# A change to a kernel

A Trainium2 kernel in raw Bass. Each change is traced through the code before it is run; then its result is given, and at the end why.

## The inputs

The reference program's inputs, by name, type and shape:

~~~text
x: float32 [6250, 128]
src: int32 [100000]
dst: int32 [100000]
edge_attr_32: float32 [100000, 32]
edge_weight: float32 [100000]
L0_gnn_W1: float32 [128, 128]
L0_gnn_b1: float32 [128]
L0_gnn_W2: float32 [128, 1]
L0_gnn_b2: float32 [1]
L0_gnn_W4: float32 [128, 128]
L0_gnn_b4: float32 [128]
L1_gnn_W0: float32 [128, 128]
L1_gnn_b0: float32 [128]
L1_gnn_W1: float32 [128, 128]
L1_gnn_b1: float32 [128]
L1_gnn_attention: float32 [2, 4, 32]
L1_gnn_scale: float32 [2, 4, 32]
L1_gnn_offset: float32 [2, 4, 32]
L2_gnn_Wq: float32 [128, 128]
L2_gnn_bq: float32 [128]
L2_gnn_Wk: float32 [128, 128]
L2_gnn_bk: float32 [128]
L2_gnn_Wv: float32 [128, 128]
L2_gnn_bv: float32 [128]
L2_gnn_We: float32 [32, 8]
L2_gnn_be: float32 [8]
L2_gnn_Wo: float32 [128, 128]
L2_gnn_bo: float32 [128]
L2_gnn_ln1_g: float32 [128]
L2_gnn_ln1_b: float32 [128]
L2_gnn_W1: float32 [128, 512]
L2_gnn_b1: float32 [512]
L2_gnn_W2: float32 [512, 128]
L2_gnn_b2: float32 [128]
L2_gnn_ln2_g: float32 [128]
L2_gnn_ln2_b: float32 [128]
L3_gnn_W1: float32 [128, 128]
L3_gnn_a_src1: float32 [4, 32]
L3_gnn_a_dst1: float32 [4, 32]
L3_gnn_b1: float32 [128]
L3_gnn_W2: float32 [128, 128]
L3_gnn_a_src2: float32 [4, 32]
L3_gnn_a_dst2: float32 [4, 32]
L3_gnn_b2: float32 [128]
~~~

## The kernel

This version passes the check below. Parts that the changes do not touch are left out, as marked.

~~~python
import concourse.bass as bass
from concourse import mybir
from contextlib import ExitStack
F32 = mybir.dt.float32
I32 = mybir.dt.int32
BF16 = mybir.dt.bfloat16
ALU = mybir.AluOpType
ACT = mybir.ActivationFunctionType
AX = mybir.AxisListType
N = 6250
E = 100000
D = 128
P = 128
CH = 784
EP = P * CH
B = 14
NG = CH // B
IT = NG // 2
# ... lines 19 to 24 left out
BIG = 1e30
# ... lines 26 to 28 left out
ROW = 132
ITEM = 138
TURN = {0: 0, 2: 1, 3: 2, 4: 3}
HEADS = [1, 4, 8, 4, 4]
HD1 = [129, 33, 17, 33, 33]
FW = [h * d for h, d in zip(HEADS, HD1)]
GW = [256, 136, 264, 136, 136]
VO = [128, 0, 128, 0, 0]
SW = [129, 136, 144, 136, 136]
ZW = [ROW, ROW, ROW, 4, 4]
GMAX, SMAX = max(GW), max(SW)
# ... lines 40 to 44 left out
    def __init__(self, sem, start=0):
        self.sem, self.count = sem, start
    def add(self, by=1):
# ... lines 48 to 50 left out
def build(nc, a, out):
    with ExitStack() as ctx:
        def sb(name, shape, dt=F32):
            return ctx.enter_context(nc.sbuf_tensor(name, shape, dt))
        def sem(name):
            return ctx.enter_context(nc.semaphore(name))
# ... lines 57 to 60 left out
        spread_wide = dram("spread_wide", [EP, ROW])
# ... lines 62 to 69 left out
        by_src = dram("by_src", [EP, ITEM])
        rows = sb("rows", [P, 2 * B * GMAX])
        dstf = sb("dstf", [P, 2, B, ROW])
        sums = sb("sums", [P, 2 * B * SMAX])
# ... lines 74 to 87 left out
        ident = sb("ident", [P, P])
        ones = sb("ones", [P, P])
# ... lines 90 to 98 left out
        b2b = sb("b2b", [P, 1])
        b1c = sb("b1c", [P, 4])
        eps = sb("eps", [P, 2])
        attr = sb("attr", [P, 2, B * 32])
# ... lines 103 to 108 stand in the diff
        mx = sb("mx", [P, 8 * (B + 1)])
        df = sb("df", [P, 8 * (B + 1)])
        ex = sb("ex", [P, 8 * (B + 1)])
        wt = sb("wt", [P, 2, B])
# ... lines 113 to 116 left out
        fixr = sb("fixr", [P, SMAX])
        fixm = sb("fixm", [P, 4, 8])
        fixk = sb("fixk", [P, 16])
        zrow = sb("zrow", [P, ROW])
        chunkf = sb("chunkf", [P, 2])
        firstk = sb("firstk", [P, 1])
        stage = rows[:, 0:KB * GMAX]
        nrows = [sums[:, k * KB * SMAX:(k + 1) * KB * SMAX] for k in range(NS)]
        o = KB * GMAX
        xT = rows[:, o:o + KB * P]
        t1 = rows[:, o + KB * P:o + 2 * KB * P].rearrange("p (b d) -> p b d", d=P)
        t2 = rows[:, o + 2 * KB * P:o + 3 * KB * P].rearrange("p (b d) -> p b d", d=P)
        o += 3 * KB * P
        zsts = [rows[:, o + k * KB * ROW:o + (k + 1) * KB * ROW] for k in range(ZS)]
        slim_at = KB * 136
        x1s = [t2, rows[:, o:o + KB * P].rearrange("p (b d) -> p b d", d=P)]
        yq = rows[:, o + KB * P:o + 2 * KB * P].rearrange("p (b d) -> p b d", d=P)
        dflat = dstf[:, :, :, :].rearrange("p s b d -> p (s b d)")
        hT = dflat[:, 0:4 * KB * P].rearrange("p (c n) -> p c n", c=4)
# ... lines 136 to 150 left out
        numbers_at = 2 * B * ITEM
# ... lines 152 to 165 left out
        highi = dflat[:, 0:CH].bitcast(I32)
        highf = dflat[:, CH:2 * CH]
        lowf = dflat[:, 2 * CH:3 * CH]
        keyf = dflat[:, 3 * CH:4 * CH]
# ... lines 170 to 172 left out
        zeros = sums[:, 0:B * ROW]
        dhotL = [hot_turned(rows, s * ntile // 2, P) for s in range(2)]
        dhotH = [hot_turned(rows, ntile + s * (B * NB // 2), NB) for s in range(2)]
        o = ntile + B * NB
        dlowb = rows[:, o:o + CH // 2].bitcast(BF16)
        dhighb = rows[:, o + CH // 2:o + CH].bitcast(BF16)
        o += CH
        dcnt = rows[:, o:o + NB]
        dincl = rows[:, o + 64:o + 64 + NB]
        begf = rows[:, o + 128:o + 128 + NB]
        dends = rows[:, o + 192:o + 192 + NB]
# ... lines 184 to 190 stand in the diff
        hotH = [hot_turned(rows, 2 * ntile + s * (B * NB // 2), NB) for s in range(2)]
        o = 2 * ntile + B * NB
        picked = rows[:, o:o + B * NB].rearrange("p (b w) -> p b w", w=NB)
        o += B * NB
        lows = [msg[:, 0:ntile].rearrange("p (b c) -> p b c", c=P), rows[:, o:o + ntile].rearrange("p (b c) -> p b c", c=P)]
        hotT = [sums[:, s * ntile:(s + 1) * ntile].rearrange("p (b w) -> p b w", b=B) for s in range(2)]
# ... lines 197 to 204 stand in the diff
        psT = psA[:, 2048:3072]
        psX = psA[:, 3072:4096]
        msgp = psA[:, 0:B * max(FW)]
        gated = psA[:, 2 * D:(B + 2) * D]
        exq = psA[:, B * max(FW):B * max(FW) + 8 * (B + 1)]
        held = psA[:, 2048:2048 + B * D].rearrange("p (b d) -> p b d", d=D)
        heldS = psA[:, 0:B * ROW].rearrange("p (b d) -> p b d", d=ROW)
        seen_at = 2048
        seenf = psA[:, seen_at:seen_at + CH]
        seen = seenf.rearrange("p (w b) -> p w b", b=16)
        earlier = psA[:, seen_at + CH:seen_at + CH + P]
        nodep = psA[:, seen_at + CH + P:seen_at + CH + P + 1]
# ... lines 217 to 223 stand in the diff
        mmO = psMf[:, 0:KB * D].rearrange("p (b d) -> p b d", d=D)
        mmH = psMf[:, 1024:1024 + KB * D].rearrange("p (b d) -> p b d", d=D)
        mmA = psMf[:, 1024 + KB * D:1024 + KB * (D + 8)].rearrange("p (b d) -> p b d", d=8)
        loaded = sem("loaded")
# ... lines 228 to 235 left out
        dbase_sums = sem("dbase_sums")
        attr_ready = sem("attr_ready")
        sort_open = sem("sort_open")
        payload_ready = sem("payload_ready")
# ... lines 240 to 248 stand in the diff
        zero_tile = sem("zero_tile")
        pool_const = sem("pool_const")
        consts = sem("consts")
        ends_ready = sem("ends_ready")
# ... lines 253 to 279 left out
        acc_step = sem("acc_step")
# ... lines 281 to 286 left out
        diag1_ready = sem("diag1_ready")
        diag1_done = sem("diag1_done")
# ... lines 289 to 303 left out
        scores_ready = sem("scores_ready")
        weights_ready = sem("weights_ready")
        sums_ready = sem("sums_ready")
# ... lines 307 to 359 left out
        def _(sp):
# ... lines 361 to 364 left out
            def chunks(tile, name, done):
                flat = a[name]
                for lo, hi in SPLIT:
                    sp.dma_start(tile[lo:hi, 0:CH], flat[lo * CH:hi * CH].rearrange("(p c) -> p c", c=CH)).then_inc(done, 16)
# ... lines 369 to 379 left out
            sp.dma_start(spread_slim.rearrange("(p c) d -> p (c d)", c=CH), sums[:, 0:CH * 4]).then_inc(slim_zeroed, 16)
            sp.dma_start(attr_tail[LASTV:CH, :].rearrange("(p r) d -> p (r d)", p=32), sums[0:32, 0:(CH - LASTV) // 32 * 32]).then_inc(attr_ready, 16)
# ... lines 382 to 388 left out
            low_all = low_rows.rearrange("r c -> (r c)").rearrange("(o n) -> o n", o=1)
            by_chunk = by_src.rearrange("(p c) k -> p c k", c=CH)
            def low_digits(g):
                sp.wait_ge(built, g + 1)
# ... lines 393 to 403 stand in the diff
                at = bass.ds(g * (B * 32), B * 32)
                for lo, hi in SPLIT:
                    sp.dma_start(attr[lo:hi, s, :], a["edge_attr_32"][lo * CH:hi * CH, :].rearrange("(p c) d -> p (c d)", c=CH)[:, at]).then_inc(attr_landed[s], 16)
                sp.dma_start(attr[P - 1:P, s, :], attr_tail.rearrange("(p c) d -> p (c d)", p=1)[:, at]).then_inc(attr_landed[s], 16)
            for ph in range(6):
# ... lines 409 to 437 left out
                if ZW[ph] == 4:
                    sp.dma_start(dflat[:, 0:CH * 4], view.rearrange("p c d -> p (c d)")).then_inc(slim_in, 16)
                if ZW[ph] == ROW:
# ... lines 441 to 447 left out
                    sp.wait_ge(ends1_copied, 1)
                    sp.dma_start(ends_src.rearrange("(b p) o -> b (p o)", p=P), endT).then_inc(ends1_saved, 16)
                if ph == 1:
                    for s in range(2):
# ... lines 452 to 465 stand in the diff
            pool.memset(dsti, N).then_inc(zero_tile, 1)
            pool.wait_ge(zero_tile, 1)
            pool.memset(src[:, :], N).then_inc(zero_tile, 1)
# ... lines 469 to 473 left out
            pool.memset(ident[:, :], 0.0).then_inc(pool_const, 1)
            pool.memset(ones[:, :], 1.0).then_inc(pool_const, 1)
            pool.iota(coli, pattern=[[1, P]], base=0, channel_multiplier=0).then_inc(pool_const, 1)
            pool.iota(fixi[:, 0:2], pattern=[[0, 2]], base=CH, channel_multiplier=CH).then_inc(pool_const, 1)
            pool.memset(sums[:, :], 0.0).then_inc(zeros_ready, 1)
            pool.wait_ge(pool_const, 5)
            pool.affine_select(out=ident[:, :], in_=ident[:, :], compare_op=ALU.not_equal, fill=1.0, base=0,
                               pattern=[[-1, P]], channel_multiplier=1).then_inc(pool_const, 1)
            pool.affine_select(out=tmpm, in_=ones[:, :], compare_op=ALU.is_gt, fill=0.0, base=0,
                               pattern=[[1, P]], channel_multiplier=-1).then_inc(pool_const, 1)
            pool.affine_select(out=tmp2, in_=ones[:, :], compare_op=ALU.is_gt, fill=0.0, base=0,
# ... lines 485 to 509 left out
            for ph in range(6):
# ... lines 511 to 534 left out
                if ph == 1:
                    scatter_edges()
                    pool.wait_ge(firstsrc_ready, 1)
# ... lines 538 to 546 stand in the diff
                        for s in range(2):
                            g = it * 2 + s
                            pool.wait_ge(idx_staged, g + (1 + TURN[ph] * (NG + 2)))
                            pool.wait_ge(rows_used, g + (1 + TURN[ph] * NG))
                            for j in range(B):
                                at = (s * B + j) * GW[ph]
                                pool.indirect_dma_start(rows[:, at:at + GW[ph]], None, table[ph][:, :],
                                                        bass.IndirectOffsetOnAxis(ap=idx[:, s, j:j + 1], axis=0)).then_inc(rows_landed[s], 16)
                    for s in range(2):
                        pool.wait_ge(sums_saved[s], 16 + 16 * IT * (TURN[ph] + 1))
                    pool.wait_ge(fix1_ready, 1)
                k = 2 if ph == 1 else 1
                pool.indirect_dma_start(fixr[:, 0:SW[ph]], None, states[ph][:, :],
                                        bass.IndirectOffsetOnAxis(ap=fixi[:, k:k + 1], axis=0)).then_inc(fix_in, 16)
                pool.wait_ge(fix_ready, ph + 1)
                pool.indirect_dma_start(states[ph][:, :], bass.IndirectOffsetOnAxis(ap=fixi[:, k:k + 1], axis=0),
                                        fixr[:, 0:SW[ph]], None).then_inc(fix_out, 16)
                pool.wait_ge(fix_out, 16 * (ph + 1))
        @block.tensor
        def _(pe):
            def turn(blocks, src_of):
                for b in range(blocks):
                    last = pe.transpose(psT[:, b * P:(b + 1) * P], src_of(b), ident[:, :])
# ... lines 570 to 572 left out
            pe.matmul(dcells, ident[:, :], zrow[:, 0:NB], start=True, stop=True)
            pe.matmul(cells, ident[:, :], zrow[:, 0:NB], start=True, stop=True)
# ... lines 575 to 580 left out
            pe.matmul(dcells, ident[:, :], zrow[:, 0:NB], start=False, stop=True, skip_group_check=True).then_inc(dhist_done, 1)
            pe.wait_ge(dbase_asked, 1)
            pe.matmul(psX[:, 0:NB], tmpm, dcnt, start=True, stop=True)
            pe.matmul(psX[:, 64:64 + NB], ones[:, :], dcnt, start=True, stop=True).then_inc(dbase_sums, 1)
            pe.wait_ge(ends_ready, 1)
            pe.transpose(psX[0:NB, 128:128 + P], dends, ident[:, :]).then_inc(endsT_ready, 1)
            pe.wait_ge(loaded, 16 * LOADS)
            def first_digits():
                pe.wait_ge(diag_ready, 1)
                pe.matmul(psX[:, 0:P], ones[:, :], tA, start=True, stop=True)
                pe.matmul(psX[:, P:2 * P], ones[:, :], tB, start=True, stop=True).then_inc(diag_done, 1)
                pe.wait_ge(keys_ready, 1)
                for b in range(7):
                    m = pe.transpose(psT[0:LB, b * P:(b + 1) * P], lowf[:, b * LB:(b + 1) * LB], ident[:, :])
# ... lines 595 to 601 left out
            def source_bases():
                pe.wait_ge(base_asked, 1)
                pe.matmul(psX[:, 256:256 + NB], tmpm, cnt, start=True, stop=True)
                pe.matmul(psX[:, 320:320 + NB], ones[:, :], cnt, start=True, stop=True).then_inc(base_sums, 1)
                pe.wait_ge(ends1_ready, 1)
                pe.transpose(psT[0:NB, 0:P], endf, ident[:, :]).then_inc(ends1_T, 1)
# ... lines 608 to 612 left out
            def rank_edges():
                pe.wait_ge(built, 3)
                prefixes(0)
                for g in range(NG):
                    s = g % 2
                    pe.wait_ge(cell_ready, g + 1)
                    for lo, hi, at in RANKS:
                        for j in range(lo, hi):
                            t = psA[:, at + (j - lo) * NB:at + (j - lo + 1) * NB]
# ... lines 622 to 630 left out
            for ph in range(5):
# ... lines 632 to 689 left out
                if ph == 0:
                    first_digits()
                    count_sources()
# ... lines 693 to 700 stand in the diff
                            g = it * 2 + s
                            pe.wait_ge(attr_landed[s], it * 48 + 48)
                            pe.wait_ge(attr_copied, g + 1)
                            for q in range(4):
                                w = P if q < 3 else 64
                                m = pe.transpose(psT[0:w, q * P:(q + 1) * P], attr[:, s, q * P:q * P + w], ident[:, :])
# ... lines 707 to 709 left out
                            for q in range(4):
                                w = P if q < 3 else 64
                                m = pe.matmul(psX[:, q * 32:q * 32 + w // 4], attrT[0:w, q * P:(q + 1) * P], Web[0:w, 0:w // 4],
                                              start=True, stop=True)
                            m.then_inc(ebias_done, 1)
                H, F, d1 = HEADS[ph], FW[ph], HD1[ph]
                last = sums[:, (B + B - 1) * SW[ph]:2 * B * SW[ph]]
                pe.wait_ge(sums_ready, NG * (ph + 1))
                if ph == 0:
                    pe.matmul(psX[:, 0:F], chains[0][:, :], last[:, 0:F], start=True, stop=True).then_inc(st_carry, 1)
# ... lines 720 to 722 left out
                for k in range(H // 4):
                    m = pe.matmul(psM[:, k, :], ones[:, :], dflat[:, k * 512:(k + 1) * 512], start=True, stop=True)
                m.then_inc(st_max, 1)
                pe.wait_ge(st_exp, ph)
                for h in range(H):
                    m = pe.transpose(psM[:, 2 + h // 4, h % 4 * P:(h % 4 + 1) * P], dflat[:, 1024 + h * P:1024 + (h + 1) * P], ident[:, :])
                m.then_inc(st_turn, 1)
                pe.wait_ge(st_copy, ph)
                for h in range(H):
                    m = pe.matmul(psX[:, h * d1:(h + 1) * d1], dflat[:, 2048 + h * P:2048 + (h + 1) * P],
                                  last[:, h * d1:(h + 1) * d1], start=True, stop=True)
                m.then_inc(st_carry, 1)
        @block.scalar
        def _(act):
# ... lines 737 to 744 left out
            for k, name in enumerate(BIAS):
                load(bias[:, k, :], a[name].rearrange("(o d) -> o d", o=1).to_broadcast([P, D]))
            load(beb[:, :], a["L2_gnn_be"].rearrange("(o d) -> o d", o=1).to_broadcast([P, 8]))
            load(b2b[:, :], a["L0_gnn_b2"].rearrange("(o d) -> o d", o=1).to_broadcast([P, 1]))
# ... lines 749 to 765 left out
            act.activation(endT, psX[0:NB, 128:128 + P], ACT.Copy).then_inc(ends_copied, 1)
# ... lines 767 to 774 left out
            def payloads():
# ... lines 776 to 778 left out
                for g in range(NG):
# ... lines 780 to 783 left out
                    act.activation(payload[:, s, :, 0:ROW].rearrange("p b (h d) -> p b h d", d=33)[:, :, :, 0:32],
                                   heldS[:, :, 0:D].rearrange("p b (h d) -> p b h d", d=32), ACT.Copy)
                    act.activation(payload[:, s, :, ROW:ROW + 4], heldS[:, :, D:ROW], ACT.Copy).then_inc(held_copied, 1)
                    act.activation(payload[:, s, :, ITEM - 2], ew[:, ce], ACT.Copy)
                    act.activation(payload[:, s, :, ITEM - 1], src[:, ce], ACT.Copy).then_inc(payload_ready, 1)
            def sorted_pass():
                n = 4 * (B + 1)
                def exponentials(g):
# ... lines 792 to 806 stand in the diff
            for ph in range(6):
                def turned():
                    t.add()
# ... lines 810 to 868 left out
                H, d1, F, W = HEADS[ph], HD1[ph], FW[ph], SW[ph]
# ... lines 870 to 878 left out
                for it in range(IT if ph != 1 else 0):
                    for s in range(2):
                        g = it * 2 + s
                        act.wait_ge(scores_ready, g + (1 + ph * NG))
                        if ph == 0:
                            act.activation(ex[:, s * B:(s + 1) * B], ex[:, s * B:(s + 1) * B], ACT.Exp, scale=-1.0, bias=b2b[:, 0:1]).then_inc(gate_ready, 1)
                            act.wait_ge(weights_ready, g + 1)
                            for j in range(B):
                                at = (s * B + j) * GW[0] + D
                                m = act.activation(gated[:, j * D:(j + 1) * D], rows[:, at:at + D], ACT.Copy, scale=wt[:, s, j:j + 1])
# ... lines 889 to 891 left out
                        else:
                            n = H * (B + 1)
                            act.activation(exq[:, 0:n], df[:, 0:n], ACT.Exp).then_inc(weights_ready, 1)
                        act.wait_ge(rows_used, g + (3 + TURN[ph] * NG))
                        act.activation(idx[:, s, :], src[:, bass.ds((g + 2) * B, B)], ACT.Copy).then_inc(idx_staged, 1)
                        act.wait_ge(sums_ready, g + (1 + ph * NG))
                        act.dma_start(states[ph][0:EP, :].rearrange("(p c) w -> p c w", c=CH)[:, bass.ds(g * B, B), :].rearrange("p b w -> p (b w)"),
                                      sums[:, s * B * W:(s + 1) * B * W]).then_inc(sums_saved[s], 16)
# ... lines 900 to 903 left out
                act.activation(dflat[:, 1024:1024 + H * P], dflat[:, 1024:1024 + H * P], ACT.Exp).then_inc(st_exp, 1)
# ... lines 905 to 911 left out
        def _(dve):
            st = Steps(dve_step)
            def link(ins):
                ins.then_inc(dve_step, 1)
                st.add()
                dve.wait_ge(dve_step, st.value())
# ... lines 918 to 924 left out
            def tt(o_, a_, b_, op):
                return dve.tensor_tensor(o_, a_, b_, op)
            def ts(o_, a_, s1, op0, s2=None, op1=None):
                if op1 is None:
                    return dve.tensor_scalar(o_, a_, s1, None, op0)
                return dve.tensor_scalar(o_, a_, s1, s2, op0, op1)
            def cp(o_, a_):
                return dve.tensor_scalar(o_, a_, 1.0, None, ALU.mult)
            def stt(o_, a_, s_, b_, op0, op1):
                return dve.scalar_tensor_tensor(o_, a_, s_, b_, op0, op1)
# ... lines 935 to 942 left out
            dve.memset(sflat[:, 276:280], -BIG).then_inc(consts, 1)
# ... lines 944 to 957 left out
            for g in range(NG):
# ... lines 959 to 961 left out
                tt(dhotH[s], dhighb[:, ce].unsqueeze(1).to_broadcast([P, NB, B]), numbers[:, 0:NB, :], ALU.is_equal).then_inc(dhist_ready, 1)
# ... lines 963 to 988 left out
            def first_edges():
                link(ts(tA, ident[:, :], dstF[:, 0:1], ALU.mult))
                dve.tensor_scalar(tB, ident[:, :], dstF[:, CH - 1:CH], None, ALU.mult).then_inc(diag_ready, 1)
# ... lines 992 to 1007 left out
            def mark_sources(g):
                ce = slice(g * B, (g + 1) * B)
                tt(hotS, lowb[:, ce].unsqueeze(1).to_broadcast([P, P, B]), numbers, ALU.is_equal)
                tt(hotSH, highb[:, ce].unsqueeze(1).to_broadcast([P, NB, B]), numbers[:, 0:NB, :], ALU.is_equal).then_inc(hist_ready, 1)
# ... lines 1012 to 1036 left out
            def build(holds, g):
# ... lines 1038 to 1043 left out
                if g:
                    dve.wait_ge(held_copied, g)
                    dve.wait_ge(dst_landed[s], 16 + 16 * IT + 16 * (g // 2))
# ... lines 1047 to 1052 left out
            def place_edges(holds, g):
# ... lines 1054 to 1068 left out
                cp(place[:, s, :], spot[:, :]).then_inc(place_ready, 1)
                dve.wait_ge(place_ready, g + 1)
            def sort_edges():
                holds = Steps(hold_step, (B - 1) * NG)
                dve.memset(payload[:, :, :, 0:ROW].rearrange("p s b (h d) -> p (s b) h d", d=33)[:, :, :, 32:33], 1.0).then_inc(ones_ready, 1)
                link(dve.memset(seenf, 0.0))
                link(cp(earlier, tmpm))
# ... lines 1076 to 1078 left out
                link(ts(cell[:, :, B], base, 1.0, ALU.mult))
                build(holds, 0)
                dve.wait_ge(zfirst_in, 32)
                dve.wait_ge(dst_landed[0], 16 + 16 * IT)
# ... lines 1083 to 1090 left out
            link(ts(b2b[:, :], b2b[:, :], -1.0, ALU.mult))
# ... lines 1092 to 1104 left out
            def bcol(name):
                return bias[:, bb(name), :].unsqueeze(1).to_broadcast([P, KB, D])
            def h4(ap, h):
                return ap.rearrange("p b (h d) -> p b h d", h=h)
# ... lines 1109 to 1115 left out
            def norm1(t, o_, last=None):
# ... lines 1117 to 1123 left out
                for b in range(KB):
                    m = ts(o_[:, b, :], t[:, b, :], spreadv[:, b, 0:1], ALU.subtract, small[:, 1, b:b + 1], ALU.mult)
# ... lines 1126 to 1129 left out
            def norm(t, tmp, h, o_, last=None):
# ... lines 1131 to 1134 left out
                link(red(sm(0, h), h4(t, h)))
                link(ts(sm(0, h), sm(0, h), 1.0 / n, ALU.mult))
                link(tt(h4(t, h), h4(t, h), sm(0, h).unsqueeze(3).to_broadcast(full), ALU.subtract))
                link(tt(h4(tmp, h), h4(t, h), h4(t, h), ALU.mult))
                ask(red(sm(1, h), h4(tmp, h)))
                link(dve.reciprocal(sm(1, h), sm(1, h)))
                m = tt(h4(o_, h), h4(t, h), sm(1, h).unsqueeze(3).to_broadcast(full), ALU.mult)
# ... lines 1142 to 1145 left out
            def sorted_pass():
                H, d1, F, W = 4, 33, ROW, 136
                n = H * (B + 1)
                e3 = ebuf[:, :].rearrange("p (h c) -> p h c", c=CH)
                fs = Steps(front_step)
                accs = Steps(acc_step, (B - 1) * NG)
                def hb(ap):
                    return ap[:, 0:n].rearrange("p (h b) -> p h b", h=H)
                def front(ins):
                    ins.then_inc(front_step, 1)
# ... lines 1156 to 1278 stand in the diff
                    if ph == 0:
                        for z in zsts:
                            link(dve.memset(z.rearrange("p (b w) -> p b w", w=ROW)[:, :, D:ROW], 0.0))
                    elif ph == 2:
                        link(dve.memset(h4(st4[:, :, D:GW[2]], 8)[:, :, :, 16:17], 1.0))
                    elif ph > 2:
                        link(dve.memset(h4(st4[:, :, 0:132], 4)[:, :, :, 32:33], 1.0))
                if ph > 0:
                    H, d1, F = HEADS[ph - 1], HD1[ph - 1], FW[ph - 1]
                def head(g):
                    dve.wait_ge(nrow_in[g % NS], nrow_at(3, g))
                    R = nrows[g % NS][:, 0:KB * SW[2]].rearrange("p (b w) -> p b w", b=KB)
                    Rh = h4(R[:, :, 0:F], 8)
                    link(ts(sm(2, 8), Rh[:, :, :, 16], 1e-8, ALU.add))
                    link(dve.reciprocal(sm(2, 8), sm(2, 8)))
                    tell(tt(h4(f1, 8), Rh[:, :, :, 0:16], sm(2, 8).unsqueeze(3).to_broadcast([P, KB, 8, 16]), ALU.mult), x)
# ... lines 1295 to 1304 left out
                def outer(g):
# ... lines 1306 to 1316 left out
                def features(g, first=False):
# ... lines 1318 to 1328 left out
                    if ph == 1:
                        link(tt(f1, Xg, R[:, :, D:D + 1].to_broadcast([P, KB, D]), ALU.mult))
                        tell(tt(f1, f1, R[:, :, 0:D], ALU.subtract), usd)
                        link(tt(f2, Ag, indeg[:, grp(g)].unsqueeze(2).to_broadcast([P, KB, D]), ALU.mult))
# ... lines 1333 to 1335 left out
                    if ph == 2:
                        Rh = h4(R[:, :, 0:F], 4)
                        link(ts(sm(2, 4), Rh[:, :, :, 32], 1e-10, ALU.max))
                        link(dve.reciprocal(sm(2, 4), sm(2, 4)))
                        tell(tt(h4(f1, 4), Rh[:, :, :, 0:32], sm(2, 4).unsqueeze(3).to_broadcast([P, KB, 4, 32]), ALU.mult), usd)
# ... lines 1341 to 1344 left out
                        link(stt(f1, f1, 0.5, Xg, ALU.mult, ALU.add))
                        norm(f1, f2, 1, f1, x)
                    if ph in (4, 5):
                        Rh = h4(R[:, :, 0:F], 4)
                        mR = R[:, :, F:F + 4]
# ... lines 1350 to 1353 left out
                        link(tt(small[:, 3, 0:28].rearrange("p (b h) -> p b h", h=4), mR, sm(5, 4), ALU.subtract))
                        ask(tt(small[:, 3, 28:56].rearrange("p (b h) -> p b h", h=4), own, sm(5, 4), ALU.subtract))
# ... lines 1356 to 1358 left out
                        tell(tt(h4(f1, 4), Rh[:, :, :, 0:32], e1.unsqueeze(3).to_broadcast([P, KB, 4, 32]), ALU.mult), usd)
# ... lines 1360 to 1369 left out
                def tables(g):
# ... lines 1371 to 1382 left out
                    scores = mmA if ph == 3 else mm256[:, :, D:D + 8]
# ... lines 1384 to 1452 left out
                H, d1, F, W, V = HEADS[ph], HD1[ph], FW[ph], SW[ph], VO[ph]
                n = H * (B + 1)
                def hb(ap):
                    return ap[:, 0:n].rearrange("p (h b) -> p h b", h=H)
# ... lines 1457 to 1463 left out
                e3 = ebuf[:, :].rearrange("p (h c) -> p h c", c=CH)
                if ph != 1:
                    for s in range(2):
                        dve.wait_ge(sums_saved[s], 16 + 16 * IT * TURN[ph])
# ... lines 1468 to 1489 left out
                def hold(s, j, first=False):
                    prev = held[:, j - 1, :] if j else held[:, B - 1, :]
# ... lines 1492 to 1503 left out
                def turn(it, last):
                    for s in range(2):
# ... lines 1506 to 1508 left out
                        S3 = sums[:, s * B * W:(s + 1) * B * W].rearrange("p (b w) -> p b w", b=B)
                        Sp = sums[:, ((2 - s) * B - 1) * W:(2 - s) * B * W]
                        ce = bass.ds(g * B, B)
                        dve.wait_ge(rows_landed[s], it * (16 * B) + (16 * B + TURN[ph] * IT * 16 * B))
# ... lines 1513 to 1525 left out
                        else:
# ... lines 1527 to 1538 left out
                            def keep_max():
                                dve.wait_ge(sums_saved[s], it * 16 + (16 + 16 * IT * TURN[ph]))
                                link(cp(S3[:, :, F:F + H].rearrange("p b h -> p h b"), hb(mx)[:, :, 1:B + 1]))
# ... lines 1542 to 1546 left out
                            e3x = hb(exq)[:, :, 1:B + 1]
# ... lines 1548 to 1555 left out
                        for j in range(B):
# ... lines 1557 to 1562 left out
                            if j:
                                dve.wait_ge(acc_step, accs.value())
                                prev = S3[:, j - 1, 0:A]
                            else:
                                prev = fixr[:, 0:A] if ph else Sp[:, 0:A]
# ... lines 1568 to 1571 left out
                            else:
                                m.then_inc(sums_ready, 1)
# ... lines 1574 to 1578 left out
                        dve.wait_ge(sums_ready, su.value())
# ... lines 1580 to 1582 left out
                if ph != 1:
                    expect(0, 0)
                    if wide:
                        dve.wait_ge(dst_landed[0], 16 + 16 * IT * ph)
# ... lines 1587 to 1598 left out
                if ph == 0:
                    dve.wait_ge(st_carry, 1)
                    dve.wait_ge(fix_in, 16)
                    dve.tensor_tensor(fixr[:, 0:F], fixr[:, 0:F], psX[:, 0:F], ALU.add).then_inc(fix_ready, 1)
# ... lines 1603 to 1613 left out
                dve.tensor_tensor(vv, vv, fixk[:, 0:H].unsqueeze(2).to_broadcast(three), ALU.subtract).then_inc(st_diff, 1)
# ... lines 1615 to 1617 left out
                dve.tensor_tensor(fixm[:, 1, 0:H], fixk[:, 0:H], fixk[:, 8:8 + H], ALU.subtract).then_inc(fix_pair, 1)
# ... lines 1619 to 1625 left out
                dve.tensor_copy(fixr[:, F:F + H], fixk[:, 8:8 + H]).then_inc(fix_ready, 1)
# ... lines 1627 to 1658 left out
~~~

## The check

Each version is built for the chip and then run in the instruction-level simulator with its race detector on. The run must end, and the outputs must be finite and agree with the reference within bounds. A version can fail by a data race, a semaphore race, a deadlock, NaN or inf, wrong values, a read of memory that it has not written, or a refusal by the build. The simulator fills memory that was never written with NaN and refuses most reads of bytes that still belong to an earlier tile. The race detector takes semaphore waits and drains, with what follows from them, as order. Queue order serves between TensorE's matmuls and transposes, except in the row-tile case below; on another engine it does not order a compute instruction's write after an earlier compute instruction's read, whatever the distance. It also counts as data races, when nothing orders them, two engines on one PSUM bank and 32-partition quadrant, reads included; two matmuls from different row tiles of one tiling mode into one bank and quadrant; and two Pool instructions in which different Q7 cores both read or both write the same 16 partitions, the cores being counted from each operand's start partition. A wait on an engine's compute instruction covers its earlier compute instructions. Most reads of SBUF or PSUM bytes last written under another tensor's name are refused, padding included.

## Change 1, to the kernel above

~~~diff
--- before.py
+++ after.py
@@ -103,6 +103,9 @@
         attrT = sb("attrT", [P, 512])
         idx = sb("idx", [P, 2, B], I32)
         cg = sb("cg", [P, 2, B])
+        cg3 = sb("cg3", [P, 3, B])
+        mx3 = sb("mx3", [P, 3, 4 * (B + 1)])
+        exs = sb("exs", [P, 2, 4 * (B + 1)])
         nf = sb("nf", [P, 8 * (B + 1) + 1])
         sc = sb("sc", [P, 8 * (B + 1)])
         fm = sb("fm", [P, 8 * (B + 1)])
@@ -184,7 +187,9 @@
         dhas = rows[:, o + 256:o + 256 + NB]
         dscr = rows[:, o + 320:o + 320 + NB]
         tA, tB = dflat[:, 0:P], dflat[:, P:2 * P]
-        outer = dflat[:, 512:512 + 2 * ITEM].rearrange("p (e k) -> p e k", k=ITEM)
+        o = (B + 1) * ITEM
+        tA1, tB1 = dflat[:, o:o + P], dflat[:, o + P:o + 2 * P]
+        outer = dflat[:, o + 2 * P:o + 2 * P + 2 * ITEM].rearrange("p (e k) -> p e k", k=ITEM)
         cslast = [outer[:, e, ITEM - 1:ITEM] for e in range(2)]
         hotL = [hot_turned(rows, s * ntile // 2, P) for s in range(2)]
         same = [hot(rows, ntile + s * ntile // 2, P) for s in range(2)]
@@ -197,8 +202,9 @@
         aflat = attr[:, :, :].rearrange("p s k -> p (s k)")
         cell = aflat[:, 0:CH].rearrange("p (w b) -> p w b", b=16)
         payload = ebuf[:, 0:2 * B * ITEM].rearrange("p (s b k) -> p s b k", s=2, b=B)
-        srows = [rows[:, k * (B + 1) * ITEM:(k + 1) * (B + 1) * ITEM].rearrange("p (b k) -> p b k", k=ITEM) for k in range(3)]
-        ssums = [sums[:, 0:B * 136], sums[:, B * 136:2 * B * 136], dflat[:, 1792:1792 + B * 136]]
+        slots = [rows[:, k * (B + 1) * ITEM:(k + 1) * (B + 1) * ITEM] for k in range(3)] + [dflat[:, 0:(B + 1) * ITEM]]
+        srows = [t.rearrange("p (b k) -> p b k", k=ITEM) for t in slots]
+        ssums = [sums[:, s * B * 136:(s + 1) * B * 136] for s in range(2)]
         psA = ctx.enter_context(nc.psum_tensor("psA", [P, 4096], F32))
         psMf = psA[:, 0:2048]
         psM = psMf.rearrange("p (a b) -> p a b", b=512)
@@ -217,7 +223,7 @@
         RANKS = [(0, 10, 3072), (10, B, 3584)]
         cells = psA[:, 3968:3968 + NB]
         dcells = psM[:, 3, 0:NB]
-        exqs = [psA[:, 2560:2560 + 4 * (B + 1)], psA[:, 3584:3584 + 4 * (B + 1)]]
+        exqs = [exs[:, s, :] for s in range(2)]
         w2p = psA[:, 2048 + B * D:2048 + B * D + D]
         mm256 = psMf[:, 0:KB * 256].rearrange("p (b d) -> p b d", d=256)
         mmX = psX[:, 0:KB * D].rearrange("p (b d) -> p b d", d=D)
@@ -240,9 +246,10 @@
         held_copied = sem("held_copied")
         ones_ready = sem("ones_ready")
         keys_in = sem("keys_in")
-        sorted_landed = [sem(f"sorted_landed{k}") for k in range(3)]
-        sorted_used = sem("sorted_used")
-        pass_saved = [sem(f"pass_saved{k}") for k in range(3)]
+        sorted_landed = [sem(f"sorted_landed{k}") for k in range(4)]
+        weighed = sem("weighed")
+        messages_made = sem("messages_made")
+        pass_saved = [sem(f"pass_saved{k}") for k in range(2)]
         front_step = sem("front_step")
         zeroed = sem("zeroed")
         slim_zeroed = sem("slim_zeroed")
@@ -393,11 +400,11 @@
                 sp.dma_start(lows[g % 2].rearrange("p b c -> p (b c)"),
                              low_all[:, g * ntile:(g + 1) * ntile].to_broadcast([P, ntile])).then_inc(low_landed[g % 2], 16)
             def sorted_rows(g):
-                if g >= 3:
-                    sp.wait_ge(sorted_used, g - 2)
+                if g >= 4:
+                    sp.wait_ge(sums_ready, NG + g - 3)
                 lo = g * B - int(g > 0)
-                sp.dma_start(srows[g % 3][:, int(g == 0):B + 1, :].rearrange("p b k -> p (b k)"),
-                             by_chunk[:, lo:(g + 1) * B, :].rearrange("p b k -> p (b k)")).then_inc(sorted_landed[g % 3], 16)
+                sp.dma_start(srows[g % 4][:, int(g == 0):B + 1, :].rearrange("p b k -> p (b k)"),
+                             by_chunk[:, lo:(g + 1) * B, :].rearrange("p b k -> p (b k)")).then_inc(sorted_landed[g % 4], 16)
             def edge_features(g):
                 s = g % 2
                 sp.wait_ge(attr_turned, g + 1)
@@ -452,14 +459,14 @@
                         sp.wait_ge(sort_out[s], 16 * B * IT)
                     sp.dma_start(outer[:, 0, :], by_chunk[:, 0, :]).then_inc(keys_in, 16)
                     sp.dma_start(outer[:, 1, :], by_chunk[:, CH - 1, :]).then_inc(keys_in, 16)
-                    for g in range(3):
+                    for g in range(4):
                         sorted_rows(g)
                     sp.wait_ge(attr_ready, 32)
                     edge_features(0)
                     edge_features(1)
                     for g in range(2, NG):
-                        if g + 1 < NG:
-                            sorted_rows(g + 1)
+                        if g + 2 < NG:
+                            sorted_rows(g + 2)
                         edge_features(g)
         @block.gpsimd
         def _(pool):
@@ -538,9 +545,14 @@
                     pool.wait_ge(ends1_saved, 16)
                     pool.indirect_dma_start(firstk[:, 0:1], None, ends_src[:, :],
                                             bass.IndirectOffsetOnAxis(ap=fixi[:, 2:3], axis=0)).then_inc(first1_end, 16)
+                    for g in range(NG):
+                        pool.wait_ge(weighed, g + 1)
+                        R4 = srows[g % 4][:, 1:B + 1, 0:ROW].rearrange("p b (h d) -> p b h d", h=4)
+                        e3 = exqs[g % 2].rearrange("p (h b) -> p h b", h=4)[:, :, 1:B + 1].rearrange("p h b -> p b h")
+                        pool.tensor_tensor(R4, R4, e3.unsqueeze(3).to_broadcast([P, B, 4, 33]), ALU.mult).then_inc(messages_made, 1)
                     pool.wait_ge(order_ready, 1)
-                    for k in range(3):
-                        pool.wait_ge(pass_saved[k], 16 * -(-(NG - k) // 3))
+                    for s in range(2):
+                        pool.wait_ge(pass_saved[s], 16 * IT)
                 else:
                     pool.wait_ge(tab_saved, 16 * KG * (TURN[ph] + 1))
                     for it in range(IT):
@@ -693,8 +705,8 @@
                 if ph == 1:
                     rank_edges()
                     pe.wait_ge(diag1_ready, 1)
-                    pe.matmul(psX[:, 0:P], ones[:, :], tA, start=True, stop=True)
-                    pe.matmul(psX[:, P:2 * P], ones[:, :], tB, start=True, stop=True).then_inc(diag1_done, 1)
+                    pe.matmul(psX[:, 0:P], ones[:, :], tA1, start=True, stop=True)
+                    pe.matmul(psX[:, P:2 * P], ones[:, :], tB1, start=True, stop=True).then_inc(diag1_done, 1)
                     pe.wait_ge(order_open, 1)
                     for it in range(IT):
                         for s in range(2):
@@ -792,15 +804,16 @@
                     act.wait_ge(scores_ready, NG + g + 1)
                     act.activation(exqs[g % 2], df[:, 0:n], ACT.Exp).then_inc(weights_ready, 1)
                 exponentials(0)
+                exponentials(1)
                 for g in range(NG):
                     act.wait_ge(attr_turned, g + 3)
                     act.activation(attrT[:, 0:3 * P], psT[:, 0:3 * P], ACT.Copy)
                     act.activation(attrT[0:64, 3 * P:4 * P], psT[0:64, 3 * P:4 * P], ACT.Copy).then_inc(attr_copied, 1)
-                    if g < NG - 1:
-                        exponentials(g + 1)
+                    if g < NG - 2:
+                        exponentials(g + 2)
                     act.wait_ge(sums_ready, NG + g + 1)
                     act.dma_start(states[1][0:EP, :].rearrange("(p c) w -> p c w", c=CH)[:, g * B:(g + 1) * B, :].rearrange("p b w -> p (b w)"),
-                                  ssums[g % 3]).then_inc(pass_saved[g % 3], 16)
+                                  ssums[g % 2]).then_inc(pass_saved[g % 2], 16)
             t = Steps(n_t)
             aq = Steps(n_act)
             ff = Steps(n_ff)
@@ -1156,123 +1169,126 @@
                     fs.add()
                 def fronted():
                     dve.wait_ge(front_step, fs.value())
+                def m3(g):
+                    return mx3[:, g % 3, :].rearrange("p (h b) -> p h b", h=H)
                 def chain_flags(g):
-                    R3 = srows[g % 3]
-                    dve.wait_ge(sorted_landed[g % 3], 16 * (g // 3 + 1))
+                    R4 = srows[g % 4]
+                    dve.wait_ge(sorted_landed[g % 4], 16 * (g // 4 + 1))
                     if g:
-                        front(tt(cg[:, g % 2, :], R3[:, 1:B + 1, ITEM - 1], R3[:, 0:B, ITEM - 1], ALU.is_equal))
+                        front(tt(cg3[:, g % 3, :], R4[:, 1:B + 1, ITEM - 1], R4[:, 0:B, ITEM - 1], ALU.is_equal))
                     else:
-                        front(dve.memset(cg[:, 0, 0:1], 0.0))
-                        front(tt(cg[:, 0, 1:B], R3[:, 2:B + 1, ITEM - 1], R3[:, 1:B, ITEM - 1], ALU.is_equal))
+                        front(dve.memset(cg3[:, 0, 0:1], 0.0))
+                        front(tt(cg3[:, 0, 1:B], R4[:, 2:B + 1, ITEM - 1], R4[:, 1:B, ITEM - 1], ALU.is_equal))
                 def chain_costs(g):
                     fronted()
-                    front(ts(hb(nf)[:, :, 1:B + 1], cg[:, g % 2, :].unsqueeze(1).to_broadcast([P, H, B]), -1.0, ALU.add, BIG, ALU.mult))
+                    front(ts(hb(nf)[:, :, 1:B + 1], cg3[:, g % 3, :].unsqueeze(1).to_broadcast([P, H, B]), -1.0, ALU.add, BIG, ALU.mult))
                 def carry_max(g):
-                    front(cp(hb(sc)[:, :, 0], hb(mx)[:, :, B]))
+                    front(cp(hb(sc)[:, :, 0], m3(g - 1)[:, :, B]))
                 def scores(g):
-                    front(cp(hb(sc)[:, :, 1:B + 1], srows[g % 3][:, 1:B + 1, ROW:ROW + 4].rearrange("p b h -> p h b")))
+                    front(cp(hb(sc)[:, :, 1:B + 1], srows[g % 4][:, 1:B + 1, ROW:ROW + 4].rearrange("p b h -> p h b")))
                 def max_so_far(g):
                     fronted()
                     front(dve.tensor_tensor_scan(fm[:, 0:n], nf[:, 0:n], sc[:, 0:n], 0.0, ALU.add, ALU.max))
                 def max_of_all(g):
                     fronted()
-                    front(dve.tensor_tensor_scan(mx[:, 0:n][:, ::-1], nf[:, 1:n + 1][:, ::-1], fm[:, 0:n][:, ::-1], 0.0, ALU.add, ALU.max))
+                    front(dve.tensor_tensor_scan(mx3[:, g % 3, :][:, ::-1], nf[:, 1:n + 1][:, ::-1], fm[:, 0:n][:, ::-1], 0.0, ALU.add, ALU.max))
                 def below_max(g):
                     fronted()
-                    tt(df[:, 0:n], sc[:, 0:n], mx[:, 0:n], ALU.subtract).then_inc(scores_ready, 1)
+                    tt(df[:, 0:n], sc[:, 0:n], mx3[:, g % 3, :], ALU.subtract).then_inc(scores_ready, 1)
                 def keep_max(g):
-                    S3 = ssums[g % 3].rearrange("p (b w) -> p b w", w=W)
-                    if g >= 3:
-                        dve.wait_ge(pass_saved[g % 3], 16 * (g // 3))
-                    front(cp(S3[:, :, F:F + H].rearrange("p b h -> p h b"), hb(mx)[:, :, 1:B + 1]))
+                    S3 = ssums[g % 2].rearrange("p (b w) -> p b w", w=W)
+                    if g >= 2:
+                        dve.wait_ge(pass_saved[g % 2], 16 * (g // 2))
+                    front(cp(S3[:, :, F:F + H].rearrange("p b h -> p h b"), m3(g)[:, :, 1:B + 1]))
                 def weigh(g):
                     e3x = hb(exqs[g % 2])[:, :, 1:B + 1]
                     dve.wait_ge(weights_ready, NG + g + 1)
-                    front(tt(e3x, e3x, srows[g % 3][:, 1:B + 1, ITEM - 2].unsqueeze(1).to_broadcast([P, H, B]), ALU.mult))
-                def messages(g):
-                    eq = hb(exqs[g % 2])
-                    Sp = ssums[(g - 1) % 3][:, (B - 1) * W:B * W]
+                    tt(e3x, e3x, srows[g % 4][:, 1:B + 1, ITEM - 2].unsqueeze(1).to_broadcast([P, H, B]), ALU.mult).then_inc(weighed, 1)
+                def carry_sums(g):
+                    Sp = ssums[1 - g % 2][:, (B - 1) * W:B * W]
+                    dve.wait_ge(weighed, g + 1)
+                    dve.wait_ge(sums_ready, NG + g)
+                    front(tt(fixr[:, 0:F].rearrange("p (h d) -> p h d", h=H), Sp[:, 0:F].rearrange("p (h d) -> p h d", h=H),
+                             hb(exqs[g % 2])[:, :, 0].unsqueeze(2).to_broadcast([P, H, d1]), ALU.mult))
                     fronted()
-                    dve.wait_ge(sums_ready, NG + g)
-                    tt(msgp[:, 0:B * F].rearrange("p (b h d) -> p b h d", b=B, h=H), h4(srows[g % 3][:, 1:B + 1, 0:F], H),
-                       eq[:, :, 1:B + 1].rearrange("p h b -> p b h").unsqueeze(3).to_broadcast([P, B, H, d1]), ALU.mult).then_inc(sorted_used, 1)
-                    front(tt(fixr[:, 0:F].rearrange("p (h d) -> p h d", h=H), Sp[:, 0:F].rearrange("p (h d) -> p h d", h=H),
-                             eq[:, :, 0].unsqueeze(2).to_broadcast([P, H, d1]), ALU.mult))
-                    dve.wait_ge(sorted_used, g + 1)
-                    fronted()
+                    dve.wait_ge(messages_made, g + 1)
                 def add_row(g, j):
-                    S3 = ssums[g % 3].rearrange("p (b w) -> p b w", w=W)
+                    S3 = ssums[g % 2].rearrange("p (b w) -> p b w", w=W)
                     if j:
                         dve.wait_ge(acc_step, accs.value())
                     prev = S3[:, j - 1, 0:F] if j else fixr[:, 0:F]
-                    m = stt(S3[:, j, 0:F], prev, cg[:, g % 2, j:j + 1], msgp[:, j * F:(j + 1) * F], ALU.mult, ALU.add)
+                    m = stt(S3[:, j, 0:F], prev, cg3[:, g % 3, j:j + 1], srows[g % 4][:, j + 1, 0:F], ALU.mult, ALU.add)
                     if j < B - 1:
                         m.then_inc(acc_step, 1)
                         accs.add()
                     else:
                         m.then_inc(sums_ready, 1)
+                def front_of(g):
+                    chain_flags(g)
+                    chain_costs(g)
+                    carry_max(g)
+                    scores(g)
+                    max_so_far(g)
+                    max_of_all(g)
+                    below_max(g)
+                    fronted()
+                    weigh(g)
                 def edge_bias(g):
                     dve.wait_ge(ebias_done, g + 2)
                     tt(e3[:, :, g * B:(g + 1) * B], psX[:, 0:8 * B].rearrange("p (b h) -> p h b", h=8),
                        beb[:, :].unsqueeze(2).to_broadcast([P, 8, B]), ALU.add).then_inc(ebias_kept, 1)
-                link(dve.memset(ssums[2][:, (B - 1) * W:B * W], 0.0))
-                link(dve.memset(mx[:, :], 0.0))
+                link(dve.memset(ssums[1][:, (B - 1) * W:B * W], 0.0))
+                link(dve.memset(mx3[:, :, :], 0.0))
                 dve.wait_ge(keys_in, 32)
                 dve.tensor_copy(fixi[:, 2:3], cslast[0]).then_inc(firstsrc_ready, 1)
-                link(ts(tA, ident[:, :], cslast[0], ALU.mult))
-                dve.tensor_scalar(tB, ident[:, :], cslast[1], None, ALU.mult).then_inc(diag1_ready, 1)
-                chain_flags(0)
-                chain_costs(0)
-                carry_max(0)
-                scores(0)
-                max_so_far(0)
-                max_of_all(0)
-                below_max(0)
-                keep_max(0)
+                link(ts(tA1, ident[:, :], cslast[0], ALU.mult))
+                dve.tensor_scalar(tB1, ident[:, :], cslast[1], None, ALU.mult).then_inc(diag1_ready, 1)
+                front_of(0)
+                front_of(1)
                 dve.wait_ge(diag1_done, 1)
                 chain_masks(1, cslast[0], cslast[1])
                 dve.tensor_copy(chunkf[:, 1:2], cslast[0]).then_inc(order_open, 1)
                 dve.wait_ge(order_open, 1)
-                weigh(0)
                 for g in range(NG):
-                    messages(g)
+                    carry_sums(g)
                     add_row(g, 0)
-                    if g < NG - 1:
-                        chain_flags(g + 1)
-                        add_row(g, 1)
-                        chain_costs(g + 1)
+                    keep_max(g)
+                    add_row(g, 1)
+                    if g < NG - 2:
+                        chain_flags(g + 2)
                         add_row(g, 2)
-                        carry_max(g + 1)
+                        chain_costs(g + 2)
                         add_row(g, 3)
-                        scores(g + 1)
+                        carry_max(g + 2)
                         add_row(g, 4)
-                        max_so_far(g + 1)
+                        scores(g + 2)
                         add_row(g, 5)
+                        max_so_far(g + 2)
                         add_row(g, 6)
-                        max_of_all(g + 1)
                         add_row(g, 7)
+                        max_of_all(g + 2)
                         add_row(g, 8)
-                        below_max(g + 1)
                         add_row(g, 9)
-                        keep_max(g + 1)
+                        below_max(g + 2)
                         add_row(g, 10)
+                        edge_bias(g)
                         add_row(g, 11)
-                        edge_bias(g)
                         add_row(g, 12)
-                        weigh(g + 1)
+                        weigh(g + 2)
                         add_row(g, 13)
                     else:
-                        for j in range(1, B):
+                        edge_bias(g)
+                        for j in range(2, B):
                             add_row(g, j)
-                        edge_bias(g)
                     if g == 4:
                         dve.wait_ge(first1_end, 16)
                         link(tt(chunkf[:, 1:2], firstk[:, 0:1], chunkf[:, 0:1], ALU.min))
                         dve.tensor_scalar(fixi[:, 2:3], chunkf[:, 1:2], -1.0, None, ALU.add).then_inc(order_ready, 1)
                 dve.wait_ge(sums_ready, 2 * NG)
                 dve.wait_ge(ebias_kept, NG + 1)
-                for k in range(3):
-                    dve.wait_ge(pass_saved[k], 16 * -(-(NG - k) // 3))
+                for s in range(2):
+                    dve.wait_ge(pass_saved[s], 16 * IT)
+                link(cp(mx[:, 0:n], mx3[:, (NG - 1) % 3, :]))
             for ph in range(6):
                 if ph < 5:
                     st4 = stage[:, 0:KB * GW[ph]].rearrange("p (b w) -> p b w", b=KB)
~~~

### Trace

1. The hunks, in order.
- Buffers: `cg3` [P,3,14], `mx3` [P,3,60] and `exs` [P,2,60] are new SBUF tensors, 168 + 720 + 480 bytes per partition.
- `tA1`, `tB1` and `outer` move to dflat offset 2070 and above.
- `srows` gets a fourth slot, dflat 0:2070. `ssums` falls from three to two, both in `sums`.
- `exqs` moves from PSUM to `exs`.
- Semaphores: four `sorted_landed`, new `weighed` and `messages_made`, no `sorted_used`, two `pass_saved`.
- SP: `sorted_rows` uses four slots and waits on `sums_ready`; four loads are issued in advance.
- Pool: makes the messages in place in `srows`; its last waits are on two `pass_saved`.
- PE: reads `tA1`, `tB1`.
- ACT: exponentials run two groups ahead; the save uses `ssums[g % 2]`.
- DVE: `front_of` runs two groups ahead, `carry_sums` replaces `messages`, and `keep_max(g)` moves inside group g after `add_row(g, 0)`.

2. Layout. dflat holds 2·14·132 = 3696 floats. Slot 3 is 0:2070, `tA1` 2070:2198, `tB1` 2198:2326, `outer` 2326:2602. These are disjoint and in bounds. Three slots in `rows` are unchanged. `ssums[0]` is sums 0:1904 and `ssums[1]` is 1904:3808, within 2·14·144 = 4032. Growth of 1368 bytes is small.

3. Does the Pool operation break an engine rule? `pool.tensor_tensor(R4, R4, e3...)` reads `srows` and `exs`, all SBUF; the Trainium skill says GpSimd cannot touch PSUM, and `exqs = [exs[:, s, :] ...]` removes that obstacle. Every operand starts at partition 0, so core k stays on its own 16 partitions. The shape [P,14,4,33] is three free dims. Legal.

4. Are Pool's inputs ready? `pool.wait_ge(weighed, g + 1)` follows `weigh(g)`, which DVE issues after waiting on `weights_ready`, NG+g+1, and, in `chain_flags`, on `sorted_landed[g % 4]`. For g = 0 the count is 16·1 on slot 0; for g = 5, 16·2 on slot 1; for g = 55, 16·14 on slot 3. Pool writes columns 0:132, while `scores` reads 132:136 and the flags read 137. DVE reads the messages after `dve.wait_ge(messages_made, g + 1)`. Closed.

5. Can a row slot be reloaded too early? `sp.wait_ge(sums_ready, NG + g - 3)`: for g = 4 that is NG+1, raised by `add_row(0, 13)`. That instruction comes after DVE waited on Pool for group 0, and a wait on a DVE instruction covers its earlier ones. For g = 55 the value is NG+52, after group 51, the slot's last tenant. Closed. For slot 3's first load, `sp.wait_ge(sort_out[s], 16 * B * IT)` stands before it; the scatter follows `place_ready`, which covers earlier DVE reads of dflat. Some lines of the sort are left out, and nothing printed contradicts this.

6. Do `exs` and `df` survive two groups ahead? `exponentials(g+2)` overwrites `exqs[g % 2]` after `scores_ready` NG+g+3. That is raised by `below_max(g+2)`, which DVE issues in group g after `carry_sums(g)` has waited on `messages_made` g+1. The read of column 0 by `carry_sums` ends with `fronted()`. `df` is rewritten by `below_max(g+2)` only after `weigh(g+1)` waited for the exponential of g+1. `sc` and `nf` are protected by the same wait and by `fronted()`.

7. The three-deep buffers. `chain_flags(g+2)` writes `cg3[(g+2) % 3]`, last read by `add_row(g-1, 13)`; `carry_sums(g)` waited `sums_ready` NG+g first. `mx3[(g+2) % 3]` was last read by `keep_max(g-1)`, a `front`, followed by `fronted()`. `carry_max(0)` reads `m3(-1)`, slot 2, cleared by `link(dve.memset(mx3[:, :, :], 0.0))`. Closed.

8. Is there a cycle of waits? DVE in group g waits for rows g+2: SP needs sums of g-2, already done, and `edge_features(g+1)`, whose PE transposes follow ACT copies. ACT's iteration g-1 needs `exponentials(g+1)`, whose scores were issued in group g-1, and `sums_ready` NG+g. ACT's iteration g then copies, so `edge_bias(g)` can finish without anything later from DVE. `keep_max(g)` needs the save of g-2, which ACT issues after `exponentials(g)`; those scores were made in group g-2. No cycle is found in the printed lines.

9. Are `ssums` rows protected from the save DMA? Now two buffers alternate. ACT issues `act.dma_start(states[1]..., ssums[g % 2]).then_inc(pass_saved[g % 2], 16)` after `sums_ready` NG+g+1. DVE's only wait on it inside the loop is in `keep_max`: `if g >= 2: dve.wait_ge(pass_saved[g % 2], 16 * (g // 2))`. The loop order is `carry_sums(g)`, `add_row(g, 0)`, `keep_max(g)`. Does `add_row(g, 0)` therefore write before the wait?

10. Run g = 0: `add_row(0, 0)` writes `sums[0:132]` on each partition, with no earlier save. At the end `sums_ready` reaches NG+1 and ACT starts the DMA reading all of sums 0:1904. Run g = 1: it uses `ssums[1]`, also with no earlier save of this pass, so `keep_max(1)` does not wait. Run g = 2: `carry_sums(2)` waits `weighed` 3, `sums_ready` NG+2 and `messages_made` 3. Then `stt(S3[:, j, 0:F], prev, ...)` with j = 0 writes sums 0:132. Only afterwards does `keep_max(2)` wait for `pass_saved[0]` ≥ 16.

11. Could another wait supply the order? The completion of group 0's save is announced through `pass_saved[0]`. ACT does not wait on it in its printed loop. Pool waits on it after all NG messages. `sums_ready`, `weighed`, `messages_made`, `weights_ready` and `sorted_landed` come from other instructions. The Trainium skill says the completion semaphore is what tells that a DMA has finished; issue on ACT's queue gives nothing. So the DMA's read of `ssums[0]` row 0 and the DVE write of row 0 are unordered. The earlier form placed `keep_max(g + 1)` in group g, before the first row of g+1.

12. The same holds at a middle trip, g = 20: the write of sums 0:132 precedes the wait for 160, while the save of group 18 may be in flight. At g = 55, row 0 of `ssums[1]` is written before the wait for 432. Row 1 and the kept maxima are safe, since they come after the wait.

13. The rest. The final `link(cp(mx[:, 0:n], ...))` copies the last group's maxima into `mx`. The last waits of 16·28 equal 28 saves per buffer. Semaphore counts have one DMA in flight per slot.

14. Weighing: the missing order for row 0 exists on every schedule, from g = 2, since no chain of waits reaches the DMA's end. The race detector judges by order rather than by timing, so lucky timing does not hide it. No earlier build refusal, hang or unwritten read was found. The forecast is a data race in SBUF `sums` between ACT's save DMA and `add_row(2, 0)`.

Verdict before the run: it fails with a data race (chance of passing: 4 in 100).

### Result

The version failed with a data race.

~~~text
RaceCondition: Single-core race (core 0)
WRITE(sums) without proper synchronization with prior op READ(sums) that updates pass_saved0 to 16, but this WRITE only waited on pass_saved0 >= 0. The prior op is SDMA packets on HWDGE queue of Activation (qActDynamicHW) engines 0,1,2,3,4,5,6,7,8,9,10,11,12,13,14,15 (#102 on engine 0).
Prior Instruction I-23665 : ACT DMACopy wait:S[sums_ready]>=57 out=[dt.float32@states136_set:[[106624, 128], [1, 1904]]] in=[dt.float32@sums_set:[[4032, 128], [1, 1904]]] queue=qActDynamicHW mode=Copy oob_is_err=True cce_op=AluOpType.bypass single_packet=False ant_dge_precooked=True  update:S[pass_saved0]+=16
Current Instruction I-34585 : DVE TensorScalarPtr wait:S[messages_made]>=3 out=[dt.float32@sums_set:[[4032, 128], [1, 132]]] in=[dt.float32@fixr_set:[[144, 128], [1, 132]], dt.float32@cg3_set+28:[[42, 128], [1, 1]], dt.float32@rows_set+4278:[[7392, 128], [1, 132]]] op0=AluOpType.mult reverse0=False op1=AluOpType.add reverse1=False apply_transpose=False is_tensor_scalar_addr=False is_scalar_tensor_tensor=True is_tensor_tensor_scan=False negate_second_output=False  update:S[acc_step]++1
~~~

## Trying a fix

Steps 9 to 11 found this: I-34585 is `add_row(2, 0)`, writing 132 floats of `sums` before `keep_max(2)` waits for `pass_saved0` to reach 16, while I-23665's save may read them. The repair puts `keep_max(g)` ahead of `add_row(g, 0)`, keeping two buffers.

~~~diff
--- before.py
+++ after.py
@@ -1252,6 +1252,6 @@
                 for g in range(NG):
                     carry_sums(g)
+                    keep_max(g)
                     add_row(g, 0)
-                    keep_max(g)
                     add_row(g, 1)
                     if g < NG - 2:
~~~

Every write of group g into `ssums[g % 2]` now follows the wait for the save of g-2. ACT issues that save without needing sums of g, so no cycle of waits arises. `carry_sums(g)` touches only the other buffer and `fixr`, and may stay in front. No count or space changes. The remaining risk is a hidden fault in left-out lines around slot 3 in dflat, or at the hand-over to phase 2. Chance of passing: 84 in 100.

The patched version passed the check.

The pass confirms that moving the wait ahead of row 0 removes the race. The patched version was not run on a chip. It cures the fault with no added wait, and gives up the overlap of `add_row(g, 0)` with the save of g-2. No other place needs mending. The forecast's "touches only the other buffer and `fixr`" is false: `carry_sums(g)` also reads `exqs[g % 2]`. Its remark on left-out lines named a risk, and the patch rests on none.

## Why change 1 failed

The rule comes from the Trainium skill's DMA page: a DMA is known to have finished only when its semaphore's full increment has arrived; that it was issued earlier does not show it.

In the kernel before the change, `keep_max(g + 1)`, with its wait, ran inside group g, ahead of the first row of g+1.

A chip has no order here either, so the saved row 0 could hold group 2's sums. Whether the timing would show it is not run.

The trace in hindsight. The forecast before the first run was right, by the real cause. Steps 9 to 11 decided it: the order `carry_sums`, `add_row(g, 0)`, `keep_max(g)`. The counts in step 12, 160 and 432, recount correctly.

Step 8 is false where it says that rows g+2 need "`edge_features(g+1)`": from g = 2 on, SP issues `sorted_rows(g + 2)` in its iteration g, after `edge_features(g-1)`, and it issues rows 2 and 3 before any `edge_features`. The verdict did not depend on it.

Step 5 rested partly on left-out sort lines, and step 8 on printed lines only. The pass of the patched version settles both for the simulator, since it differs from the failing version only in the place of `keep_max(g)`.

To carry over. When buffers that a DMA saves are cut in number, or the writes to them are reordered, check that a wait that covers the save's full count, direct or through another engine, precedes the next tenant's first write to the saved bytes, not merely a later one.
